# A change to a kernel

A Trainium2 kernel in raw Bass. Each change is traced through the code before it is run; then its result is given, and at the end why.

## The kernel

This version passes the check below. Parts that the changes do not touch are left out, as marked.

~~~python
from contextlib import ExitStack
import numpy as np
import concourse.bass as bass
from concourse import mybir
F32 = mybir.dt.float32
I32 = mybir.dt.int32
BF16 = mybir.dt.bfloat16
ALU = mybir.AluOpType
ACT = mybir.ActivationFunctionType
AX = mybir.AxisListType
P = 128
DEPTH = 4
TPG = 4
TPUS = (1, 2)
class Chain:
    def __init__(self, eng, sem):
        self.eng, self.sem, self.n, self.i, self.per = eng, sem, 0, None, 0
    def value(self):
        return self.n if self.i is None else self.i * self.per + (self.n - self.start * self.per)
    def link(self, ins):
        ins.then_inc(self.sem, 1)
        self.n += 1
        self.eng.wait_ge(self.sem, self.value())
    def enter(self, i, per, start=0):
        self.i, self.per, self.at, self.start = i, per, self.n, start
# ... lines 26 to 28 left out
def build(nc, a, out):
    N, D = a["x"].shape
    E = a["src"].shape[0]
    NT = -(-N // P)
# ... lines 33 to 35 left out
    H, _, O = a["L0_gnn_Ws"].shape
# ... lines 37 to 39 left out
    KD = D // P
    MT = (2 * N + NE * (P - 1)) // P
# ... lines 42 to 44 left out
    W1 = D + 2
    T1 = 3 * D + 2
    A1 = D + R
    CH = 5
# ... lines 49 to 59 left out
    def sb(name, shape, dt=F32, c=ctx):
        return c.enter_context(nc.sbuf_tensor(name, shape, dt))
    def ps(name, shape, c):
        return c.enter_context(nc.psum_tensor(name, shape, F32))
    phase_sems = []
    def sem(name):
        phase_sems.append(nc.alloc_semaphore(name=name))
        return phase_sems[-1]
# ... lines 68 to 77 left out
    unit_tile = [sb(f"unit_tile{l}", [P, 512 // TPUS[l]], I32) for l in range(2)]
    ident = sb("ident", [P, P])
    ident_b = sb("ident_b", [P, P], BF16)
    own = [sb(f"own{l}", [P, NT, h, 3], BF16) for l, h in enumerate((H, 1))]
# ... lines 82 to 84 left out
    before = sb("before", [P, P])
    padrow = sb("padrow", [P, NT])
    eps = sb("eps", [P, 1])
    sixes = sb("sixes", [P, NT, 6])
    norm_of = sb("norm_of", [P, 4, NT])
    turn = {e: ctx.enter_context(nc.semaphore(f"turn_{e}")) for e in ("pool", "dve", "act", "sp", "pe")}
# ... lines 91 to 100 stand in the diff
                step(s, None)
        def locate(s, dyn, shift):
            if dyn is None:
                g = s + shift
                return None if g < 0 or g >= G else (g, g // depth, g % depth)
            q, r = dyn
            return q * depth + (r + shift), q + (r + shift) // depth, (r + shift) % depth
        def back(eng, s, g, n, per=1, extra=0):
            if not isinstance(g, int) or g - n >= 0:
                eng.wait_ge(s, (g - n + 1) * per + extra)
        return pipeline, locate, back
    by_tiles = ring(NT, CH)
    def bank(eng, s, at):
        t, q, r = at
        by_tiles[2](eng, s, t, next(n for n in range(1, CH + 1) if (r - n) % CH % 2 == r % 2))
    def split_own(link, l):
        v = nc.vector
        value, rest = own_f[l][:, 0, :, :], own_f[l][:, 1, :, :]
# ... lines 119 to 128 left out
    class Dense:
        def __init__(self, tag, c, width):
# ... lines 131 to 136 left out
            self.spread, self.std, self.normed, self.turned, self.copied, self.product, self.used = (
                sem(tag + "_" + n) for n in ("spread", "std", "normed", "turned", "copied", "product", "used"))
# ... lines 139 to 153 left out
        def scalar_std(self, act, i, t0, n):
# ... lines 155 to 157 left out
            nc.scalar.activation(var, var, ACT.Sqrt, bias=eps[:, :], scale=1.0 / D).then_inc(self.std, 1)
# ... lines 159 to 174 left out
        def copy(self, act, at):
# ... lines 176 to 178 left out
            nc.scalar.activation(self.xT[:, r, :, :],
                                 self.psT[:, r % 2, 0:D].rearrange("p (a b) -> p a b", a=KD),
                                 ACT.Copy).then_inc(self.copied, 1)
        def products(self, pe, at, weight):
            t, q, r = at
            pe.wait_ge(self.copied, t + 1)
# ... lines 185 to 188 left out
            ins.then_inc(self.product, 1)
        def run_pe(self, pe, weight):
            def step(s, dyn):
                nxt, now = (self.locate(s, dyn, d) for d in (1, 0))
                if nxt is not None:
                    self.transposes(pe, nxt)
                if now is not None:
                    self.products(pe, now, weight)
# ... lines 197 to 200 left out
        def run_dve(self, dve, use):
            def step(s, dyn):
                soon, now = (self.locate(s, dyn, d) for d in (2, 0))
                if soon is not None:
                    self.norm(dve, soon)
                if now is not None:
                    dve.wait_ge(self.product, now[0] + 1)
                    use(now)
            self.pipeline(dve, 2, 0, step)
    class Sort:
        def __init__(self, tag, c, rows, cols, buckets, unit, units, oh=None, run=None, psum=None):
# ... lines 212 to 225 left out
        def vector(self, dve, link, bucket, tile_of_unit, where, parts, placed):
# ... lines 227 to 229 left out
            flat = "p b c -> p (b c)"
# ... lines 231 to 268 left out
    CK = 8
# ... lines 270 to 273 left out
    KC = COLS // CK
    TILES = 4 * P
    CHUNKS = TILES * P // CK
    assert E == EP * EC and EC % CB == 0 and N < PIECE and ROWS <= P and NBLK * NB <= 512
# ... lines 278 to 283 stand in the diff
    ones_b = sb("ones_b", [P, P], BF16)
    before_b = sb("before_b", [P, P], BF16)
    quad = sb("quad", [P, KC])
    dump = sb("dump", [P, NBLK])
    unumber = sb("unumber", [P, 4])
    rec_d = [dram(f"records{l}", (CHUNKS + NBLK * SROWS * KC, CK * FIELDS[l]), F32) for l in range(2)]
    seg = [sb(f"seg{l}", [P, ST[l]]) for l in range(2)]
    other = [sb(f"other{l}", [P, ST[l]], I32) for l in range(2)]
    weight0 = sb("weight0", [P, ST[0]])
    etype1 = sb("etype1", [P, ST[1]])
    relscore1 = sb("relscore1", [P, ST[1]])
    class EdgeSort:
# ... lines 296 to 300 left out
        def keep_places(self, c):
# ... lines 302 to 309 left out
            self.totals, self.counted, self.addressed, self.unit_ready, self.unit_turned, self.unit_kept = (
                sem(tag + n) for n in ("totals", "counted", "addressed", "unit_ready", "unit_turned", "unit_kept"))
# ... lines 312 to 337 left out
        def count(self, pe, total, earlier):
            flat = self.tot[:, :, :].rearrange("p k b -> p (k b)")
            pe.matmul(total[:, 0:NBLK * NB], ones_b[0:EP, :], flat, start=True, stop=True)
            pe.matmul(earlier[0:EP, 0:NBLK * NB], before_b[0:EP, 0:EP], flat, start=True, stop=True)\
                .then_inc(self.counted, 1)
        def starts(self, dve, link, work, total, earlier):
            v = nc.vector
            nn = NBLK * NB
            flat = [work[:, j * nn:(j + 1) * nn] for j in range(8)]
# ... lines 347 to 353 left out
            dve.wait_ge(self.counted, 1)
# ... lines 355 to 371 left out
            per = self.tpu * P // CK
# ... lines 373 to 384 left out
            delta, step = by_block(flat[7]), by_block(flat[5])
# ... lines 386 to 493 left out
    with ExitStack() as c:
# ... lines 495 to 516 left out
        dn = Dense("ln0", c, W0)
# ... lines 518 to 523 left out
        with nc.Block() as block:
            @block.sync
            def _(sp):
                flat = "(p c) -> p c"
                sp.dma_start(raw[:, 0, :], a["src"].rearrange(flat, p=EP)).then_inc(loaded, 16)
                sp.dma_start(raw[:, 1, :], a["dst"].rearrange(flat, p=EP)).then_inc(loaded, 16)
                sp.dma_start(elem[:, :], a["edge_weight"].rearrange(flat, p=EP)).then_inc(loaded, 16)
                sp.dma_start(raw[:, 2, :], a["edge_type_200"].rearrange(flat, p=EP)).then_inc(loaded, 16)
# ... lines 532 to 547 left out
                def store(s, dyn):
                    t, q, r = dn.locate(s, dyn, 0)
                    sp.wait_ge(fready, t + 1)
                    sp.dma_start(table0[bass.ds(t * P, P), :], frow[:, r, :]).then_inc(fstored[r], 16)
# ... lines 552 to 556 left out
            def _(pool):
# ... lines 558 to 581 left out
                g.tensor_copy(ident_b[:, :], ident[:, :]).then_inc(consts, 1)
# ... lines 583 to 589 left out
            def _(dve):
# ... lines 591 to 612 left out
                dve.sem_inc(wready, 1)
# ... lines 614 to 620 left out
                def features(at):
# ... lines 622 to 626 left out
                    v.tensor_tensor(own_f[0][:, 0, bass.ds(t, 1), :].rearrange("p a h -> p (a h)"),
                                    dn.psF[:, r % 2, A0:W0], biasrow[:, A0:W0], ALU.add).then_inc(dn.used, 1)
                dn.run_dve(dve, features)
                dve.wait_ge(dn.used, NT)
# ... lines 631 to 653 left out
    def edge_phase(l, c, table, width, accw, acc, heads, post):
        tag = f"e{l}_"
        tpu = TPUS[l]
        units = TPG // tpu
        rows = sb(tag + "rows", [P, DEPTH, TPG, width + (R // 2 if l else 0)], c=c)
        gidx = sb(tag + "gidx", [P, DEPTH, TPG], I32, c=c)
        oh = sb(tag + "oh", [P, DEPTH, TPG, P], BF16, c=c)
        ohT = sb(tag + "ohT", [P, 2, TPG, P], BF16, c=c)
# ... lines 662 to 672 stand in the diff
        with nc.Block() as block:
            @block.sync
            def _(sp):
                if post.get("sync"):
                    post["sync"](sp, S)
                else:
                    sp.wait_ge(S["acc_zero"], 2)
            @block.gpsimd
            def _(pool):
                nc.gpsimd.memset(acc[:, NT // 2:, :], 0.0).then_inc(S["acc_zero"], 1)
                def step(s, dyn):
                    at = locate(s, dyn, 0)
                    if at is None:
                        return
                    g, q, r = at
                    back(pool, S["summed"], g, DEPTH)
                    pool.wait_ge(S["gidx_ready"], g + 1)
                    hold(pool, "pool")
                    for t in range(TPG):
                        pool.indirect_dma_start(
                            out=rows[:, r, t, 0:width], out_offset=None, in_=table,
                            in_offset=bass.IndirectOffsetOnAxis(ap=gidx[:, r, t:t + 1], axis=0))\
                            .then_inc(fetched[r], 16)
                pipeline(pool, 0, 0, step)
            @block.vector
            def _(dve):
                v = nc.vector
# ... lines 700 to 705 stand in the diff
                def onehots(at):
                    g, q, r = at
                    back(dve, S["summed"], g, DEPTH)
                    v.tensor_tensor(oh[:, r, :, :], seg[l][:, bass.ds(g * TPG, TPG)].unsqueeze(2).to_broadcast([P, TPG, P]),
                                    psI[:, 0:P].unsqueeze(1).to_broadcast([P, TPG, P]), ALU.is_equal)\
                        .then_inc(S["oh_ready"], 1)
# ... lines 712 to 719 stand in the diff
                        dve.wait_ge(S["summed"], g + 1)
                    if not (isinstance(g, int) and g == 0 and j == 0):
                        dve.wait_ge(S["added"], g * units + j)
                    d = acc[:, bass.ds(tiles[j], 1), :].rearrange("p a w -> p (a w)")
                    v.tensor_tensor(d, d, psO[:, units * (r % (4 // units)) + j, 0:accw], ALU.add).then_inc(S["added"], 1)
                def step(s, dyn):
                    nxt, now, last = (locate(s, dyn, d) for d in (2, 0, -2))
                    if last is not None:
                        tiles = tiles_of(last)
                    for j, score in enumerate(post["score"]):
                        if now is not None:
                            score(dve, v, now, rows, psA, sc, S, fetched)
                        if last is not None and j < units:
                            add(last, tiles, j)
                    if nxt is not None:
                        onehots(nxt)
                    if now is not None:
                        post["payload"][0](dve, v, now, rows, psA, sc, S)
                    if nxt is not None and post.get("onehots"):
# ... lines 739 to 745 stand in the diff
                    g, q, r = at
                    if not isinstance(g, int) or g >= DEPTH:
                        act.wait_ge(fetched[r], q * (16 * TPG))
                        hold(act, "act")
                    nc.scalar.activation(gidx[:, r, :], other[l][:, bass.ds(g * TPG, TPG)], ACT.Copy)\
                        .then_inc(S["gidx_ready"], 1)
                def step(s, dyn):
                    soon, nxt, now = (locate(s, dyn, d) for d in (3, 1, 0))
                    if now is not None:
                        post["exp"](act, now, rows, psA, sc, S)
                    if nxt is not None:
                        g, q, r = nxt
                        act.wait_ge(S["turned"], g + 1)
                        back(act, S["own_e"], g, 2)
                        nc.scalar.activation(ohT[:, r % 2, :, :].rearrange("p t n -> p (t n)"), psT[:, :],
                                             ACT.Copy).then_inc(S["ohT_ready"], 1)
                    if soon is not None:
                        indices(soon)
                    if now is not None and post.get("scale"):
# ... lines 765 to 789 stand in the diff
                        pe.wait_ge(S["oh_ready"], g + 1)
                        back(pe, S["ohT_ready"], g, 1)
                        for t in range(TPG):
                            ins = pe.transpose(psT[:, t * P:(t + 1) * P], oh[:, r, t, :], ident_b[:, :])
                        ins.then_inc(S["turned"], 1)
                    if last is not None:
                        g, q, r = last
                        pe.wait_ge(S["payload"], g + 1)
                        if post.get("spread"):
                            pe.wait_ge(S["weight_kept"], g + 1)
                        if post.get("widen"):
                            pe.wait_ge(S["widened"], g + 1)
                        for t in range(TPG):
                            u = t // tpu
                            if t % tpu == 0:
                                back(pe, S["added"], g, 4 // units, per=units, extra=u + 1 - units)
# ... lines 806 to 812 stand in the diff
        with ExitStack() as c:
            edge_term = sb("edge_term", [P, ST[0], H], c=c)
            awe = sb("awe", [P, H, 2 * O + 1], c=c)
            abb = sb("abb", [P, H], c=c)
            s_score, own_summed = sem("l0_score_steps"), sem("l0_own_summed")
            wide = sb("wide_oh", [P, DEPTH, TPG, P], c=c)
# ... lines 819 to 832 left out
            def l0_own(dve, v, at, rows, psA, sc, S, fetched):
                g, q, r = at
                dve.wait_ge(S["own_e"], g + 1)
                v.tensor_reduce(sc[:, r % 2, :, :], psA[:, r % 2, 0:TPG * H * 3]
                                .rearrange("p (t h j) -> p t h j", t=TPG, h=H), AX.X, ALU.add).then_inc(S["own_used"], 1)
            def l0_edge(dve, v, at, rows, psA, sc, S, fetched):
                g, q, r = at
                s = sc[:, r % 2, :, :]
                dve.wait_ge(S["own_used"], g + 1)
                v.tensor_tensor(s, s, edge_term[:, bass.ds(g * TPG, TPG), :], ALU.add).then_inc(own_summed, 1)
            def l0_pair(dve, v, at, rows, psA, sc, S, fetched):
# ... lines 844 to 846 left out
                dve.wait_ge(fetched[r], q * (16 * TPG) + 16 * TPG)
# ... lines 848 to 855 left out
            def l0_exp(act, at, rows, psA, sc, S):
                g, q, r = at
                act.wait_ge(S["score"], g + 1)
                nc.scalar.activation(spread(psA, r), sc[:, r % 2, :, :], ACT.Exp).then_inc(S["weight"], 1)
                nc.scalar.activation(rows[:, r, :, D:D + H], sc[:, r % 2, :, :], ACT.Exp)\
                    .then_inc(S["weight_kept"], 1)
            def l0_payload(dve, v, at, rows, psA, sc, S):
# ... lines 863 to 865 left out
                v.tensor_tensor(f, f, spread(psA, r).unsqueeze(3).to_broadcast([P, TPG, H, O]), ALU.mult)\
                    .then_inc(S["payload"], 1)
            def l0_widen(act, at, oh, S):
# ... lines 869 to 873 left out
                nc.scalar.activation(wide[:, r, :, :], oh[:, r, :, :], ACT.Copy).then_inc(S["widened"], 1)
            def l0_product(pe, out, oh, rows, r, t, start, stop):
                return pe.matmul(out[:, 0:A0], wide[:, r, t, :], rows[:, r, t, :], start=start, stop=stop)
            edge_phase(0, c, table0, A0, A0, acc0, H,
                       dict(sync=l0_sync, bulk=l0_bulk, score=(l0_own, l0_edge, l0_pair, l0_clamp), exp=l0_exp,
                            payload=(l0_payload,), spread=True, widen=l0_widen, product=l0_product))
        with ExitStack() as c:
# ... lines 881 to 902 left out
            rel_loaded, w3_loaded, spent_free, rel_t, rel_c, rel_p = (
# ... lines 904 to 908 left out
            with nc.Block() as block:
                @block.sync
                def _(sp):
# ... lines 912 to 914 left out
                    rest = expert_in.rearrange("(p s) d -> p s d", p=P)
                    for s0 in range(0, MT, 8):
                        n = min(8, MT - s0)
                        sp.dma_start(rest[:, s0:s0 + n, :], zero[:, 0:n, :]).then_inc(zfilled, 16)
# ... lines 919 to 941 left out
                def _(dve):
# ... lines 943 to 952 left out
                    dve.sem_inc(spent_free, 1)
# ... lines 954 to 956 left out
                    def logits(at):
                        t, q, r = at
                        v.tensor_tensor(prob[:, bass.ds(t, 1), :].rearrange("p a e -> p (a e)"),
                                        dn.psF[:, r % 2, 0:NE], gb[:, :], ALU.add).then_inc(dn.used, 1)
                        dn.normalised(XN[:, bass.ds(t, 1), :].rearrange("p a d -> p (a d)"), t).then_inc(kept_rows, 1)
                    dn.run_dve(dve, logits)
                    dve.wait_ge(kept_rows, NT)
                    dve.wait_ge(dn.used, NT)
# ... lines 965 to 1040 left out
            with ExitStack() as cc:
# ... lines 1042 to 1081 left out
                pipeline, locate, back = ring(MT, DEPTH)
                with nc.Block() as block:
                    @block.sync
                    def _(sp):
                        def step(s, dyn):
                            t, q, r = locate(s, dyn, 0)
                            back(sp, S["turned"], t, DEPTH)
                            sp.dma_start(xs[:, r, :], expert_in[bass.ds(t * P, P), :]).then_inc(xland[r], 16)
                            back(sp, S["y"], t, DEPTH)
                            hold(sp, "sp")
                            e = sp.value_load(texp[0:1, bass.ds(t, 1)], min_val=0, max_val=NE - 1)
                            for w, d in ((w1s, a["L0_ffn_w1"]), (w2s, a["L0_ffn_w2"]), (w3s, a["L0_ffn_w3"])):
                                sp.dma_start(w[:, r, :, :], d[bass.ds(e, 1), :, :]
                                             .rearrange("e (j p) n -> p (e j) n", p=P)).then_inc(wland[r], 16)
# ... lines 1096 to 1140 left out
                    def _(act):
                        for s in range(-1, MT + 1):
                            if s + 1 < MT:
# ... lines 1144 to 1147 left out
                                nc.scalar.activation(xsT[:, t % 2, :, :], psX[:, 0:D].rearrange("p (a b) -> p a b", a=KD),
                                                     ACT.Copy).then_inc(S["xsT_ready"], 1)
# ... lines 1150 to 1201 left out
                end_phase()
    c1.close()
    with ExitStack() as c4:
        acc1 = sb("acc1", [P, NT, A1], c=c4)
# ... lines 1206 to 1229 stand in the diff
                    @block.sync
                    def _(sp):
                        sp.dma_start(wn[:, :, 0:D], a["L1_gnn_weight_neighbor"].rearrange("(j p) n -> p j n", p=P))\
                            .then_inc(wloaded, 16)
                        for e, w in enumerate(("L1_gnn_loop_weight", "L1_gnn_evolve_loop_weight")):
                            sp.dma_start(wl[:, :, e * D:(e + 1) * D], a[w].rearrange("(j p) n -> p j n", p=P))\
                                .then_inc(wl_loaded, 16)
                        def store(s, dyn):
                            t, q, r = dn.locate(s, dyn, 0)
                            sp.wait_ge(fready, t + 1)
                            sp.dma_start(table1[bass.ds(t * P, P), :], frow[:, r, :]).then_inc(fstored[r], 16)
# ... lines 1241 to 1246 stand in the diff
                            for j in range(2 if i < NCH else 0):
                                for t in range(i * CH, (i + 1) * CH):
                                    at = j * NT + t
                                    pool.indirect_dma_start(
                                        out=token_rows[j][:, t, :], out_offset=None, in_=expert_out,
                                        in_offset=bass.IndirectOffsetOnAxis(ap=tokslot[:, at:at + 1], axis=0))\
                                        .then_inc(token_land[i % 2], 16)
                            if i:
                                pool.wait_ge(token_land[(i - 1) % 2], 32 * CH * ((i + 1) // 2))
                                pool.sem_inc(token_have, 1)
                    @block.vector
                    def _(dve):
# ... lines 1259 to 1265 left out
                        dve.sem_inc(wready, 1)
                        dve.wait_ge(rel_p, 1)
# ... lines 1268 to 1279 left out
                        def moments(i):
                            mix(i)
                            hold(dve, "dve")
# ... lines 1283 to 1288 left out
                                dve.wait_ge(moment_steps, i * dn.LINKS + steps[0])
                            dn.moments(dve, link, i, i * CH, CH)
                            assert steps[0] == dn.LINKS
# ... lines 1292 to 1299 stand in the diff
                            v.tensor_tensor(parts[:, r, 2 + D:2 + 2 * D], rest1[:, r, :], parts[:, r, 2:2 + D],
                                            ALU.subtract).then_inc(fready, 1)
                        def step(s, dyn):
                            soon, last, prior = (dn.locate(s, dyn, d) for d in (2, -1, -2))
                            if soon is not None:
                                if soon[2] == 0:
                                    moments(soon[1])
                                dn.norm(dve, soon)
                            if prior is not None:
                                lows(prior)
                            if last is not None:
                                rests(last)
                        dn.pipeline(dve, 2, 2, step)
                        dve.wait_ge(dn.used, NT)
                        split_own(link, 1)
                    @block.scalar
                    def _(act):
                        def step(s, dyn):
                            now, last, prior = (dn.locate(s, dyn, d) for d in (0, -1, -2))
                            if now is not None:
                                t, q, r = now
                                if s == 0:
# ... lines 1322 to 1331 stand in the diff
                                t, q, r = last
                                act.wait_ge(dn.product, t + 1)
# ... lines 1334 to 1351 stand in the diff
                        pe.wait_ge(wloaded, 16)
                        for b, n in ((0, P), (1, R - P)):
                            for j in range(KD):
                                ins = pe.matmul(psR[0:n, b * D:(b + 1) * D], relT[:, j, b * P:b * P + n],
# ... lines 1356 to 1374 stand in the diff
            inverse = sb("inverse", [P, 2, TPG], c=c)
            mine = sb("own_sum1", [P, 2, TPG], c=c)
            steps, tail, own_summed, leaked = (sem("l1_" + n) for n in ("steps", "tail", "own_summed", "leaked"))
            def l1_onehots(v, at, rows, psI, S):
                g, q, r = at
                v.tensor_tensor(rows[:, r, :, :].bitcast(BF16)[:, :, T1:T1 + R], etype1[:, bass.ds(g * TPG, TPG)].unsqueeze(2).to_broadcast([P, TPG, R]),
                                psI[:, 0:R].unsqueeze(1).to_broadcast([P, TPG, R]), ALU.is_equal)\
                    .then_inc(S["counted"], 1)
            def l1_edge(dve, v, at, rows, psA, sc, S, fetched):
                g, q, r = at
                dve.wait_ge(fetched[r], q * (16 * TPG) + 16 * TPG)
                v.tensor_tensor(sc[:, r % 2, :, :], rows[:, r, :, 0:1],
                                relscore1[:, bass.ds(g * TPG, TPG)].unsqueeze(2), ALU.add).then_inc(steps, 1)
# ... lines 1388 to 1394 stand in the diff
                s = sc[:, r % 2, :, :]
                dve.wait_ge(S["own_used"], g + 1)
                dve.wait_ge(steps, g + 1)
                v.tensor_tensor(s, s, mine[:, r % 2, :].unsqueeze(2), ALU.add).then_inc(own_summed, 1)
            def l1_leak(dve, v, at, rows, psA, sc, S, fetched):
# ... lines 1400 to 1403 left out
            def l1_shift(dve, v, at, rows, psA, sc, S, fetched):
# ... lines 1405 to 1407 left out
                v.tensor_tensor(s, s, s, ALU.subtract).then_inc(S["score"], 1)
# ... lines 1409 to 1412 left out
            def l1_scale(act, at, oh, S):
# ... lines 1414 to 1416 left out
                act.wait_ge(S["counted"], g + 1)
                for t in range(TPG):
                    ins = nc.scalar.activation(oh[:, r, t, :], oh[:, r, t, :], ACT.Copy,
                                               scale=inverse[:, r % 2, t:t + 1])
                ins.then_inc(S["payload"], 1)
            def l1_inverse(dve, v, at, rows, psA, sc, S):
                g, q, r = at
                dve.wait_ge(S["weight"], g + 1)
                if not isinstance(g, int) or g >= 2:
                    dve.wait_ge(S["payload"], g - 1)
                v.reciprocal(inverse[:, r % 2, :], sc[:, r % 2, :, 0]).then_inc(tail, 1)
            def l1_share(dve, v, at, rows, psA, sc, S):
                g, q, r = at
# ... lines 1430 to 1435 stand in the diff
                pe.matmul(out[:, 0:D], lhs, row[:, 2:2 + D], start=False, stop=False)
# ... lines 1437 to 1443 stand in the diff
            deg = sb("deg", [P, 2, NT], c=c)
            upd = sb("upd", [P, CH, D], c=c)
            psC = ps("psC", [P, 2, 512], c)
            psG = ps("psG", [P, 2, 512], c)
            chain, updated = sem("chain5"), sem("updated")
            cready, cturned, ccopied, gsum = sem("c_ready"), sem("c_turned"), sem("c_copied"), sem("g_sum")
            added, clamped, looped = sem("u_added"), sem("u_clamped"), sem("u_looped")
            pipeline, locate, back = by_tiles
            with nc.Block() as block:
                @block.vector
                def _(dve):
# ... lines 1455 to 1459 left out
                    def update(s, dyn):
# ... lines 1461 to 1465 left out
                        v.scalar_tensor_tensor(xt, loop, deg[:, 0, at], xt, ALU.mult, ALU.add).then_inc(looped, 1)
                        dve.wait_ge(gsum, t + 1)
                        v.tensor_tensor(upd[:, r, :], psG[:, b, 0:D], agg, ALU.add).then_inc(added, 1)
                        dve.wait_ge(looped, t * 2 + 1)
                        v.scalar_tensor_tensor(xt, evolve, deg[:, 1, at], xt, ALU.mult, ALU.add).then_inc(looped, 1)
# ... lines 1471 to 1475 left out
                        dve.wait_ge(looped, t * 2 + 2)
# ... lines 1477 to 1481 left out
                def _(act):
                    def step(s, dyn):
                        soon, nxt = (locate(s, dyn, d) for d in (2, 1))
                        if nxt is not None:
                            t, q, r = nxt
                            act.wait_ge(cturned, t + 1)
                            back(act, gsum, t, CH)
                            nc.scalar.activation(cntT[:, r, 0, :], psC[:, r % 2, 0:P], ACT.Copy)
                            nc.scalar.activation(cntT[0:R - P, r, 1, :], psC[0:R - P, r % 2, P:2 * P], ACT.Copy)\
                                .then_inc(ccopied, 1)
                        if soon is not None:
                            t, q, r = soon
                            back(act, cturned, t, CH)
                            hold(act, "act")
                            nc.scalar.activation(cnt[:, r, :],
                                                 acc1[:, bass.ds(t, 1), D:A1].rearrange("p a w -> p (a w)"),
                                                 ACT.Copy).then_inc(cready, 1)
                    pipeline(act, 2, 0, step)
                @block.tensor
                def _(pe):
                    def step(s, dyn):
                        nxt, now = (locate(s, dyn, d) for d in (1, 0))
                        if nxt is not None:
                            t, q, r = nxt
                            pe.wait_ge(cready, t + 1)
                            bank(pe, ccopied, nxt)
                            pe.transpose(psC[:, r % 2, 0:P], cnt[:, r, 0:P], ident[:, :])
                            pe.transpose(psC[0:R - P, r % 2, P:2 * P], cnt[:, r, P:R], ident[:, :])\
                                .then_inc(cturned, 1)
                        if now is not None:
                            t, q, r = now
                            pe.wait_ge(ccopied, t + 1)
                            bank(pe, added, now)
                            pe.matmul(psG[:, r % 2, 0:D], cntT[:, r, 0, :], relW[:, 0, :], start=True, stop=False)
                            pe.matmul(psG[:, r % 2, 0:D], cntT[0:R - P, r, 1, :], relW[0:R - P, 1, :], start=False,
                                      stop=True).then_inc(gsum, 1)
                    pipeline(pe, 1, 0, step)
            end_phase()
    with ExitStack() as c:
        dn = Dense("ln4", c, 1)
# ... lines 1522 to 1547 left out
        with nc.Block() as block:
            @block.sync
            def _(sp):
# ... lines 1551 to 1558 left out
                sp.wait_ge(dn.used, NT)
# ... lines 1560 to 1563 left out
                with sp.Fori(0, NCH - 1) as i:
                    sp.wait_ge(final, i + 1)
                    sp.dma_start(out[bass.ds(i * (CH * P), CH * P), :].rearrange("(t p) d -> p t d", p=P),
                                 X[:, bass.ds(i * CH, CH), :]).then_inc(outd, 16)
# ... lines 1568 to 1574 left out
            def _(dve):
# ... lines 1576 to 1580 left out
                def scores(at):
                    t, q, r = at
                    v.tensor_tensor(score[:, bass.ds(t, 1)], dn.psF[:, r % 2, 0:1], brc[:, :], ALU.add)\
                        .then_inc(dn.used, 1)
                    dn.normalised(Z[:, bass.ds(t, 1), :].rearrange("p a d -> p (a d)"), t).then_inc(kept_rows, 1)
# ... lines 1586 to 1591 left out
                for t in range(NT):
                    own = score[:, t:t + 1]
# ... lines 1594 to 1717 left out
~~~

## The check

Each version is built for the chip and then run in the instruction-level simulator with its race detector on. The run must end, and the outputs must be finite and agree with the reference within bounds. A version can fail by a data race, a semaphore race, a deadlock, NaN or inf, wrong values, a read of memory that it has not written, or a refusal by the build. The simulator fills memory that was never written with NaN and refuses most reads of bytes that still belong to an earlier tile.

## Change 1, to the kernel above

~~~diff
--- before.py
+++ after.py
@@ -91,10 +91,15 @@
     def hold(eng, name):
         eng.sem_inc(turn[name], 1)
     def ring(G, depth):
-        def pipeline(eng, ahead, behind, step):
+        def pipeline(eng, ahead, behind, step, beside=None, turns=0):
             for s in range(-ahead, depth):
                 step(s, None)
-            with eng.Fori(1, G // depth - 1) as q:
+            if beside:
+                with eng.Fori(1, 1 + turns) as q:
+                    for r in range(depth):
+                        step(None, (q, r))
+                        beside(q, r)
+            with eng.Fori(1 + turns, G // depth - 1) as q:
                 for r in range(depth):
                     step(None, (q, r))
             for s in range((G // depth - 1) * depth, G + behind):
@@ -278,6 +283,7 @@
     UNITS = [(E + NBLK * NT * (CK - 1) + NT * (u * P - 1)) // (u * P) for u in TPUS]
     GROUPS = [-(-n * u // TPG) for n, u in zip(UNITS, TPUS)]
     ST = [g * TPG for g in GROUPS]
+    UNITS_L = [s // u for s, u in zip(ST, TPUS)]
     FIELDS = (2, 3)
     assert max(ST) <= TILES
     NUM = 10 * NBLK * NB + NBLK * KC * NB
@@ -662,11 +668,18 @@
         sc = sb(tag + "sc", [P, 2, TPG, heads], c=c)
         psT = c.enter_context(nc.psum_tensor(tag + "psT", [P, 1024], BF16))[:, 0:512]
         psI = ps(tag + "psI", [P, 512], c)
-        psA = ps(tag + "psA", [P, 2, 512], c)
+        psA = ps(tag + "psA", [P, 2, 512], c) if l == 0 else ps(tag + "psA", [P, 1, 512], c)
+        na = psA.shape[1]
         psO = ps(tag + "psO", [P, 4, 512], c)
         names = ("oh_ready", "turned", "ohT_ready", "own_e", "own_used", "score", "weight", "payload",
                  "summed", "added", "gidx_ready", "counted", "table_done", "acc_zero", "weight_kept", "widened")
         S = {n: sem(tag + n) for n in names}
+        terms = heads * 3
+        seen = sb(tag + "own_of_unit", [P, UNITS_L[l], terms], BF16, c=c)
+        ownT = sb(tag + "own_turned", [NT, terms, P], BF16, c=c)
+        at_tile = sb(tag + "at_tile", [NT, UNITS_L[l]], BF16, c=c)
+        own_turned, own_placed, own_spread, own_kept, tile_marked = (
+            sem(tag + n) for n in ("own_turned", "own_placed", "own_spread", "own_kept", "tile_marked"))
         fetched = [sem(tag + f"rows_landed{r}") for r in range(DEPTH)]
         chain = sem(tag + "chain")
         pipeline, locate, back = ring(GROUPS[l], DEPTH)
@@ -700,6 +713,17 @@
                 v.memset(acc[:, 0:NT // 2, :], 0.0).then_inc(S["acc_zero"], 1)
                 link = Chain(dve, chain).link
                 link(v.tensor_copy(psI[:, 0:R], iota[:, :]))
+                v.tensor_scalar(at_tile[:, :], unit_tile[l][0:NT, 0:UNITS_L[l]], unumber[0:NT, 0:1], None, ALU.is_equal)\
+                    .then_inc(tile_marked, 1)
+                per = min(4, terms)
+                for k in range(terms // per):
+                    dve.wait_ge(own_turned, k + 1)
+                    v.tensor_copy(ownT[:, k * per:(k + 1) * per, :],
+                                  psO[0:NT, k, 0:per * P].rearrange("p (k n) -> p k n", n=P)).then_inc(own_placed, 1)
+                for k in range(terms):
+                    dve.wait_ge(own_spread, k + 1)
+                    v.tensor_copy(seen[:, :, k], psO[:, 3 if k % 2 else k // 2 % 3, 0:UNITS_L[l]])\
+                        .then_inc(own_kept, 1)
                 dve.wait_ge(S["acc_zero"], 2)
                 if post.get("bulk"):
                     post["bulk"](dve, S, link)
@@ -712,8 +736,9 @@
                 def tiles_of(at):
                     g, q, r = at
                     hold(dve, "dve")
-                    return [dve.value_load(unit_tile[l][0:1, bass.ds(g * units + j, 1)], min_val=0, max_val=NT - 1)
-                            for j in range(units)]
+                    return nc.values_load_multi_w_load_instructions(
+                        unit_tile[l][0:1, bass.ds(g * units, units)], engines=[mybir.EngineType.DVE], min_val=0,
+                        max_val=NT - 1, skip_runtime_bounds_check_because="starts counted up to a unit, less one")[1]
                 def add(at, tiles, j):
                     g, q, r = at
                     if j == 0:
@@ -739,7 +764,7 @@
                         post["onehots"](v, nxt, rows, psI, S)
                     if now is not None and len(post["payload"]) > 1:
                         post["payload"][1](dve, v, now, rows, psA, sc, S)
-                pipeline(dve, 2, 2, step)
+                pipeline(dve, 2, 2, step, turns=post.get("turns", 0))
             @block.scalar
             def _(act):
                 def indices(at):
@@ -765,25 +790,37 @@
                         post["scale"](act, now, oh, S)
                     if now is not None and post.get("widen"):
                         post["widen"](act, now, oh, S)
-                pipeline(act, 3, 0, step)
+                pipeline(act, 3, 0, step, post.get("act_beside"), post.get("turns", 0))
             @block.tensor
             def _(pe):
+                per = min(4, terms)
+                for k in range(terms):
+                    ins = pe.matmul(psO[0:NT, k // per, k % per * P:(k % per + 1) * P],
+                                    own[l][:, :, :, :].rearrange("p t h j -> p t (h j)")[:, :, k], ident_b[:, :],
+                                    start=True, stop=True)
+                    if k % per == per - 1:
+                        ins.then_inc(own_turned, 1)
+                pe.wait_ge(tile_marked, 1)
+                pe.wait_ge(own_placed, terms // per)
+                for k in range(terms):
+                    if k >= 2:
+                        pe.wait_ge(own_kept, k - 1)
+                    pe.matmul(psO[:, 3 if k % 2 else k // 2 % 3, 0:UNITS_L[l]], ownT[:, k, :], at_tile[:, :],
+                              start=True, stop=True).then_inc(own_spread, 1)
+                pe.wait_ge(own_kept, terms)
                 def step(s, dyn):
                     nxt, now, last = (locate(s, dyn, d) for d in (1, 0, -1))
                     if now is not None:
                         g, q, r = now
-                        hold(pe, "pe")
-                        tiles = [pe.value_load(unit_tile[l][0:1, bass.ds(g * units + j, 1)], min_val=0, max_val=NT - 1)
-                                 for j in range(units)]
                         pe.wait_ge(S["ohT_ready"], g + 1)
-                        back(pe, S["own_used"], g, 2)
+                        back(pe, S["own_used"], g, na)
                         if post.get("spread"):
                             back(pe, S["payload"], g, 2)
                         hold(pe, "pe")
                         for t in range(TPG):
-                            ins = pe.matmul(psA[:, r % 2, t * 3 * heads:(t + 1) * 3 * heads], ohT[:, r % 2, t, :],
-                                            own[l][:, bass.ds(tiles[t // tpu], 1), :, :]
-                                            .rearrange("p a h j -> p (a h j)"), start=True, stop=True)
+                            ins = pe.matmul(psA[:, r % na, t * 3 * heads:(t + 1) * 3 * heads], ohT[:, r % 2, t, :],
+                                            seen[:, bass.ds(g * units + t // tpu, 1), :]
+                                            .rearrange("p a k -> p (a k)"), start=True, stop=True)
                         ins.then_inc(S["own_e"], 1)
                     if nxt is not None:
                         g, q, r = nxt
@@ -806,7 +843,7 @@
                             ins = post["product"](pe, psO[:, units * (r % (4 // units)) + u, :], oh, rows, r, t,
                                                   t % tpu == 0, t % tpu == tpu - 1)
                         ins.then_inc(S["summed"], 1)
-                pipeline(pe, 1, 1, step)
+                pipeline(pe, 1, 1, step, post.get("pe_beside"), post.get("turns", 0))
         end_phase()
     with ExitStack() as c2:
         acc0 = sb("acc0", [P, NT, A0], c=c2)
@@ -1206,24 +1243,21 @@
         relW = sb("relW", [P, 2, D], c=c4)
         loops = sb("loops", [P, NT, 2 * D], c=c4)
         with ExitStack() as c:
+            wl = sb("wl", [P, KD, 2 * D], c=c)
             with ExitStack() as cc:
                 dn = Dense("ln2", cc, W1)
                 wn = sb("wn", [P, KD, W1], c=cc)
                 frow = sb("frow1", [P, CH, T1 // 2], c=cc)
                 parts = frow[:, :, :].bitcast(BF16)
-                whole = sb("whole1", [P, CH, D], c=cc)
                 rest1 = sb("rest1", [P, CH, D], c=cc)
                 psR = ps("psR", [P, 512], cc)
                 flat = acc1[:, :, :].rearrange("p t w -> p (t w)")
                 token_rows = (flat[:, 0:NT * D].rearrange("p (t d) -> p t d", t=NT),
-                              sb("token_rows1", [P, NT, D], c=cc))
-                wl = flat[:, NT * D:NT * D + 2 * KD * D].rearrange("p (j n) -> p j n", j=KD)
-                psL = ps("psL", [P, 2, 512], cc)
-                looped, loop_kept, wl_loaded = sem("looped"), sem("loop_kept"), sem("wl_loaded")
+                              loops[:, :, D:2 * D])
+                turned_kept, wl_loaded = sem("turned_kept"), sem("wl_loaded")
                 token_land, token_have, mixed = [sem("tok_l0"), sem("tok_l1")], sem("tok_have"), sem("tok_mixed")
                 wloaded, wready, chain = sem("w4_loaded"), sem("w4_ready"), sem("chain4")
-                rel_p, whole_ready, high_ready, rest_ready, mid_ready = (
-                    sem("f4_" + n) for n in ("rel_product", "whole", "high", "rest", "mid"))
+                rel_p, high_ready, mid_ready = (sem("f4_" + n) for n in ("rel_product", "high", "mid"))
                 fready, fstored = sem("f4_ready"), [sem(f"f4st{r}") for r in range(CH)]
                 moment_steps = sem("moment_steps")
                 with nc.Block() as block:
@@ -1241,6 +1275,7 @@
                         dn.pipeline(sp, 0, 0, store)
                         for r in range(CH):
                             sp.wait_ge(fstored[r], 16 * NCH)
+                        sp.wait_ge(wl_loaded, 32)
                     @block.gpsimd
                     def _(pool):
                         for i in range(NCH + 1):
@@ -1292,8 +1327,8 @@
                         def rests(at):
                             t, q, r = at
                             dve.wait_ge(high_ready, t + 1)
-                            v.tensor_tensor(rest1[:, r, :], whole[:, r, :], parts[:, r, 2 + 2 * D:T1], ALU.subtract)\
-                                .then_inc(rest_ready, 1)
+                            v.tensor_tensor(rest1[:, r, :], dn.psF[:, r % 2, 0:D], parts[:, r, 2 + 2 * D:T1],
+                                            ALU.subtract).then_inc(dn.used, 1)
                         def lows(at):
                             t, q, r = at
                             dve.wait_ge(mid_ready, t + 1)
@@ -1322,10 +1357,13 @@
                                     dn.scalar_std(act, 0, 0, CH)
                                 if r == CH - 2 and not (isinstance(q, int) and q == NCH - 1):
                                     dn.scalar_std(act, q + 1, (q + 1) * CH, CH)
+                                if not isinstance(t, int) or t >= CH:
+                                    act.wait_ge(turned_kept, t - (CH - 1))
+                                    hold(act, "act")
                                 dn.copy(act, now)
                             if prior is not None:
                                 t, q, r = prior
-                                act.wait_ge(rest_ready, t + 1)
+                                act.wait_ge(dn.used, t + 1)
                                 nc.scalar.activation(parts[:, r, 2:2 + D], rest1[:, r, :], ACT.Copy)\
                                     .then_inc(mid_ready, 1)
                             if last is not None:
@@ -1334,18 +1372,14 @@
                                 if not isinstance(t, int) or t >= CH:
                                     act.wait_ge(fstored[r], q * 16)
                                 hold(act, "act")
-                                nc.scalar.activation(whole[:, r, :], dn.psF[:, r % 2, 0:D], ACT.Copy)\
-                                    .then_inc(whole_ready, 1)
                                 nc.scalar.activation(frow[:, r, 0:1], dn.psF[:, r % 2, D:D + 1], ACT.Copy)
                                 nc.scalar.activation(own_f[1][:, 0, bass.ds(t, 1), :].rearrange("p a h -> p (a h)"),
-                                                     dn.psF[:, r % 2, D + 1:W1], ACT.Copy).then_inc(dn.used, 1)
-                                act.wait_ge(whole_ready, t + 1)
-                                nc.scalar.activation(parts[:, r, 2 + 2 * D:T1], whole[:, r, :], ACT.Copy)\
+                                                     dn.psF[:, r % 2, D + 1:W1], ACT.Copy)
+                                nc.scalar.activation(parts[:, r, 2 + 2 * D:T1], dn.psF[:, r % 2, 0:D], ACT.Copy)\
                                     .then_inc(high_ready, 1)
-                                act.wait_ge(looped, t + 1)
-                                hold(act, "act")
-                                nc.scalar.activation(loops[:, bass.ds(t, 1), :].rearrange("p a n -> p (a n)"),
-                                                     psL[:, r % 2, :], ACT.Copy).then_inc(loop_kept, 1)
+                                nc.scalar.activation(loops[:, bass.ds(t, 1), 0:D].rearrange("p a n -> p (a n)"),
+                                                     dn.xT[:, r, :, :].rearrange("p j n -> p (j n)"), ACT.Copy)\
+                                    .then_inc(turned_kept, 1)
                         dn.pipeline(act, 0, 2, step)
                     @block.tensor
                     def _(pe):
@@ -1356,19 +1390,12 @@
                                                 wn[:, j, 0:D], start=(j == 0), stop=(j == KD - 1))
                         ins.then_inc(rel_p, 1)
                         pe.wait_ge(wready, 1)
-                        pe.wait_ge(wl_loaded, 32)
                         def step(s, dyn):
                             nxt, now = (dn.locate(s, dyn, d) for d in (1, 0))
                             if nxt is not None:
                                 dn.transposes(pe, nxt)
                             if now is not None:
                                 t, q, r = now
-                                pe.wait_ge(dn.copied, t + 1)
-                                bank(pe, loop_kept, now)
-                                for j in range(KD):
-                                    ins = pe.matmul(psL[:, r % 2, :], dn.xT[:, r, j, :], wl[:, j, :],
-                                                    start=(j == 0), stop=(j == KD - 1))
-                                ins.then_inc(looped, 1)
                                 dn.products(pe, now, wn)
                         dn.pipeline(pe, 1, 0, step)
                 end_phase()
@@ -1388,7 +1415,7 @@
             def l1_own(dve, v, at, rows, psA, sc, S, fetched):
                 g, q, r = at
                 dve.wait_ge(S["own_e"], g + 1)
-                v.tensor_reduce(mine[:, r % 2, :], psA[:, r % 2, 0:TPG * 3].rearrange("p (t j) -> p t j", t=TPG),
+                v.tensor_reduce(mine[:, r % 2, :], psA[:, 0, 0:TPG * 3].rearrange("p (t j) -> p t j", t=TPG),
                                 AX.X, ALU.add).then_inc(S["own_used"], 1)
             def l1_pair(dve, v, at, rows, psA, sc, S, fetched):
                 g, q, r = at
@@ -1430,6 +1457,29 @@
                 dve.wait_ge(tail, g * 2 + 1)
                 v.tensor_tensor(inverse[:, r % 2, :], sc[:, r % 2, :, 0], inverse[:, r % 2, :], ALU.mult)\
                     .then_inc(tail, 1)
+            psL = ps("psL", [P, 512], c)
+            staged = sb("turned_tile", [P, KD, P], c=c)
+            staged_ready, looped, loop_kept = sem("l1_staged"), sem("l1_looped"), sem("l1_loop_kept")
+            def l1_act_beside(q, r):
+                act = nc.scalar
+                tile = loops[:, bass.ds(q - 1, 1), :].rearrange("p a n -> p (a n)")
+                if r == 0:
+                    act.wait_ge(looped, q - 1)
+                    hold(act, "act")
+                    act.activation(staged[:, :, :].rearrange("p j n -> p (j n)"), tile[:, 0:D], ACT.Copy)\
+                        .then_inc(staged_ready, 1)
+                if r == 2:
+                    act.wait_ge(looped, q)
+                    hold(act, "act")
+                    act.activation(tile, psL[:, :], ACT.Copy).then_inc(loop_kept, 1)
+            def l1_pe_beside(q, r):
+                pe = nc.tensor
+                if r == 1:
+                    pe.wait_ge(staged_ready, q)
+                    pe.wait_ge(loop_kept, q - 1)
+                    for j in range(KD):
+                        ins = pe.matmul(psL[:, :], staged[:, j, :], wl[:, j, :], start=(j == 0), stop=(j == KD - 1))
+                    ins.then_inc(looped, 1)
             def l1_product(pe, out, oh, rows, r, t, start, stop):
                 lhs, row = oh[:, r, t, :], rows[:, r, t, :].bitcast(BF16)
                 pe.matmul(out[:, 0:A1], lhs, row[:, 2 + 2 * D:T1 + R], start=start, stop=False)
@@ -1437,7 +1487,8 @@
                 return pe.matmul(out[:, 0:D], lhs, row[:, 2 + D:2 + 2 * D], start=False, stop=stop)
             edge_phase(1, c, table1, T1 // 2, A1, acc1, 1,
                        dict(onehots=l1_onehots, score=(l1_own, l1_edge, l1_pair, l1_leak, l1_shift), exp=l1_exp,
-                            scale=l1_scale, payload=(l1_inverse, l1_share), product=l1_product))
+                            scale=l1_scale, payload=(l1_inverse, l1_share), product=l1_product,
+                            act_beside=l1_act_beside, pe_beside=l1_pe_beside, turns=NT))
         with ExitStack() as c:
             cnt = sb("cnt", [P, CH, R], c=c)
             cntT = sb("cntT", [P, CH, 2, P], c=c)
~~~

### Trace

1. The hunks, in the order of the diff.
- `ring.pipeline`: new `beside` and `turns`. An extra Fori runs under `if beside:`, and the old Fori now starts at `1 + turns`.
- `UNITS_L`: units per layer.
- Edge-phase allocations: psA has one bank in layer 1. New buffers are `seen`, `ownT`, `at_tile`, with five semaphores.
- DVE prologue: `at_tile`, `ownT` and `seen` are written, the last two with psO as the source.
- `tiles_of`: one multi-value load.
- DVE call: `turns=post.get("turns", 0)` without `beside`.
- ACT and PE calls: `beside` and `turns`. PE gains prologue matmuls, and its own-score matmul reads `seen`.
- Layer-1 table phase: psL, `whole` and their waits go. `token_rows[1]` moves into `loops[:, :, D:2 * D]`, `wl` moves out, and `turned_kept` is new.
- `l1_own`: reads psA bank 0.
- Layer-1 edge phase: psL, `staged`, the two `beside` functions and `turns=NT`.

2. PSUM in the edge phase. Layer 0 takes psT 1 bank (1024 BF16 is 2 KiB), psI 1, psA 2 and psO 4, 8 in all. Layer 1 takes psL 1, psT 1, psI 1, psA 1 and psO 4, also 8. This fits. The size of `seen` depends on E, which is not printed, so no SBUF total can be formed.

3. Prologue transposes. Each matmul takes `own[l]` column k as [P, NT] against `ident_b` [P, P] and gives [NT, P] in bank k // per. Layer 1 has terms = 3 and per = 3, so one bank and one `own_turned` increment. DVE waits `own_turned, k + 1` and increments `own_placed`. PE waits `own_placed, terms // per` before it reuses the banks. The operands are BF16 in SBUF and the output is in PSUM, which is legal.

4. Prologue spread. Banks for k = 0, 1, 2, 3, 4 are 0, 3, 1, 3, 2. Does k = 3 overwrite bank 3 before DVE has read k = 1? PE waits `own_kept, k - 1` = 2, which means k = 0 and k = 1 are copied. At k = 6, bank 0 was used at k = 0, and the wait for 5 covers it. `pe.wait_ge(own_kept, terms)` then covers both the reads of `seen` and the first products into psO. Width: `max(ST) <= TILES` = 512, so a row fits one bank. The writers of `unumber` and `unit_tile` are left out.

5. psA with one bank. `back(pe, S["own_used"], g, na)` with na = 1 waits for own_used >= g, so group g - 1 has been reduced before group g is written. Layer 0 keeps na = 2. The index is `r % na`, and `l1_own` reads 0. They agree.

6. Table phase. `rests` now reads `dn.psF[:, r % 2, 0:D]` on DVE. Does it collide with ACT reads of that bank? DVE waits `high_ready, t + 1`, carried by the last ACT read of the bank. The Trainium skill, on PSUM, forbids two engines in one bank at once, and that wait separates them. `dn.used` comes from DVE after its read, and ACT waits `dn.used, t + 1` for the prior tile. ACT at step s needs used for s - 2, which DVE gives at its step s - 1 from high_ready at ACT step s - 1. There is no cycle.

7. `xT` slot r. ACT reads it into `loops[.., 0:D]` and increments `turned_kept`. The rewrite at t waits t - 4, so tile t - 5 is kept. The indirect DMAs write columns D to 2D, which are disjoint from 0 to D. `wl` is waited for by `sp.wait_ge(wl_loaded, 32)` before the phase ends.

8. The beside functions. With q = 1, ACT at r = 0 waits looped >= 0, stages tile 0 and gives staged_ready = 1. PE at r = 1 waits staged_ready >= 1 and loop_kept >= 0, then gives looped = 1. ACT at r = 2 waits looped >= 1, writes tile 0 and gives loop_kept = 1. The last trip has q = NT and tile NT - 1. At q = 2, staging waits looped >= 1, so PE has finished with `staged`. These functions are sound on their own.

9. Does every engine visit the same groups with the new Foris? Layer 0 has `turns` = 0 and no `beside`, so the main Fori is (1, G // depth - 1), as before. In layer 1, ACT and PE have `beside`: Fori (1, 1 + NT), then (1 + NT, G // 4 - 1), with no gap. Pool passes no `turns` and starts at 1. DVE runs `pipeline(dve, 2, 2, step, turns=NT)` with `beside=None`. The block under `if beside:` is not emitted, yet its main Fori still starts at `1 + turns` = 1 + NT. Turns q = 1 to NT are absent on DVE.

10. Following that with values. DVE's static steps s = -2 to 3 call `onehots(nxt)` for groups 0 to 5, so `oh_ready` stops at 6. They call `l1_own` for groups 0 to 3, so `own_used` stops at 4. The next DVE step is q = 1 + NT, r = 0, group 4 * NT + 4. After loading the tiles for `last`, its first score is `l1_own`, which waits `S["own_e"]` >= 4 * NT + 5.

11. Can PE reach that? For group 6 PE waits `pe.wait_ge(S["oh_ready"], g + 1)` = 7, while the value is 6. For group 5 it waits own_used >= 5, while the value is 4. So own_e can reach 5 at most, for groups 0 to 4. DVE needs 9 even with NT = 1. Only DVE increments oh_ready and own_used, and DVE is parked. ACT then starves on turned, and Pool on gidx_ready or summed.

12. Would an empty main Fori rescue DVE? Suppose that, with G // 4 - 1 <= 1 + NT, DVE went to its static tail starting at (G // 4 - 1) * 4. The groups between 4 and there are still missing, and `l1_own` waits for an own_e that PE cannot give. No G with turns to skip rescues DVE.

13. Ranking. The layer-0 path and the table phase close on the printed lines. The skipped DVE turns in layer 1 are met on every schedule and end in mutual waiting between DVE (own_e) and PE (own_used, oh_ready). No wrong value can reach the output first, since the kernel does not get past this phase. `values_load_multi_w_load_instructions` and the SBUF total remain unseen, and are lesser risks. The forecast is a deadlock in the layer-1 edge phase.

Verdict before the run: it deadlocks (chance of passing: 3 in 100).

### Result

The version deadlocked.

~~~text
DeadlockException: Deadlock detected!
simulate(): machine quiescent with 7 timeline(s) still parked — deadlock:
  Core 0: PE waits for ACT, ACT waits for DVE, DVE waits for PE.
  The program has branches, so an instruction said to be still to come may never run.
  Core 0: PE is stuck at I-12028 (EventSemaphore, just before kernel.py:821): e1_ohT_ready (Sem114) is 5 and must be >= 6. ACT I-11525 (Activation, kernel.py:785) would add 1, but comes 3 instructions after I-11520, where ACT is stuck; 12 more instructions would add to it.
  Core 0: ACT is stuck at I-11520 (Activation, kernel.py:1439): e1_score (Sem117) is 4 and must be >= 5. DVE I-10935 (TensorTensor, kernel.py:1435) would add 1, but comes 14 instructions after I-10895, where DVE is stuck; 9 more instructions would add to it.
  Core 0: DVE is stuck at I-10895 (TensorReduce, kernel.py:1418): e1_own_e (Sem115) is 5 and must be >= 105. PE I-11996 (Matmult, kernel.py:821) adds 1 on each pass of its loop, and PE is stuck in that loop at I-12028; 13 more instructions would add to it.
  Core 0: SP is stuck at I-12582 (EventSemaphore): barrier_Pool_Activation_PE_DVE_SP_release (Sem97) is 0 and must be >= 1. PL I-12585 (EventSemaphore, just before kernel.py:69) would add 4, but comes 68 instructions after I-10630, where PL is stuck; 4 more instructions would add to it.
  ... the rest is left out
~~~

## Trying a fix

Steps 9 to 11 found this fault. With their NT at 25, 4 * NT + 5 is the 105 that DVE's TensorReduce wants from e1_own_e, which stopped at 5. The DVE call must cover q from 1; without `beside` it needs no `turns`, as Pool's call shows.

~~~diff
--- before.py
+++ after.py
@@ -765,5 +765,5 @@
                     if now is not None and len(post["payload"]) > 1:
                         post["payload"][1](dve, v, now, rows, psA, sc, S)
-                pipeline(dve, 2, 2, step, turns=post.get("turns", 0))
+                pipeline(dve, 2, 2, step)
             @block.scalar
             def _(act):
~~~

DVE again runs one loop from q = 1, so every group gets its one-hots and scores, while ACT and PE split the same range at 26. The wanted 105 shows that G // 4 - 1 is at least 26, so their split repeats no group. No buffer or count is added. The risk is a fault in groups past 4 or in the beside work over 25 turns, which the first run never reached. Chance of passing: 90 in 100.

The patched version passed the check.

The passing run confirms the cause: the patch cures it and adds no waits. DVE keeps one loop while ACT and PE keep theirs split, so no overlap and no aim of the change is lost. "Groups past 4" as unreached needs care: group 4 was unfinished, and group 5 already had its one-hots and transposes. The beside work was first reached now. The patched version was not run on a chip.

## Why change 1 failed

The deciding rule is in the code: every engine must visit the same groups, because each waits for counts that the others give once a group. Before the change `pipeline` had no `turns`, and its one loop ran from 1 for every caller, so no call could skip a group. A chip would hang too, since no instruction can meet these waits. The Trainium skill's page on debugging hangs lists an unsatisfiable set of semaphore waits as a usual cause.

The trace in hindsight. The forecast was right. Step 9 decided it, and step 10's counts hold.

Step 11 is false in "ACT then starves on turned": PE has turned group 5, and ACT is held at group 4 by the missing score. The two waits that step 11 gives for PE are in the code and could not be met, but PE reaches neither: it stops earlier, at group 5, on `S["ohT_ready"]`, before its `own_used` wait. Step 13's "mutual waiting between DVE (own_e) and PE (own_used, oh_ready)" is false: the cycle runs through ACT, on `ohT_ready` and `score`.

The first run built and reached layer 1, which settles the space doubt of step 2. Steps 3 and 4 rested partly on left-out writers. The trace named no second fault, and the patched version's run showed none.

To carry over. When a shared loop helper gains a peeled loop under one argument and a later start under another, list for each engine's call which turns it visits, and compare the semaphore totals at the first group after the peel.
